# A change to a kernel

A Trainium2 kernel in Tile. Each change is traced through the code before it is run; then its result is given, and at the end why.

## The inputs

From the reference program:

~~~python
kernel_name = 'mk_adj_preln_d2_adj_512_cc55c8'
def setup_inputs(seed: int = 0):
    np.random.seed(seed)
    _w = jnp.asarray
    def _rec_inputs():
        import jax
        import jax.numpy as jnp
        _gk = jax.random.key(seed)
        x = -0.001547 + 1.001 * jax.random.normal(jax.random.fold_in(_gk, 1), (128, 128, 512), jnp.float32)
        _w = (1.0 + jnp.arange(128, dtype=jnp.float32)) ** -0.5
        _w = _w / _w.mean()
        _pij = jnp.clip(0.03125 * _w[:, None] * _w[None, :], 0.0, 1.0)
        _a = jax.random.uniform(jax.random.fold_in(_gk, 2), (128, 128)) < _pij
        _a = jnp.logical_or(_a, jnp.swapaxes(_a, -1, -2))
        _a = jnp.logical_or(_a, jnp.eye(128, dtype=bool))
        _af = _a.astype(jnp.float32)
        _af = _af * jax.random.uniform(jax.random.fold_in(_gk, 3), (128, 128), jnp.float32, 0.05, 0.237401)
        adj = _af
        return x, adj
    x, adj = _rec_inputs()
    def _L0_gnn_setup():
        import jax, jax.numpy as jnp
        import numpy as np
        key = jax.random.key(seed)
        k1, k2, k3, k4 = jax.random.split(key, 4)
        B, D, N = (4, 128, 512)
        scale = 1.0 / np.sqrt(2 * D)
        x = jax.random.normal(k1, (B, D, N), dtype=jnp.float32)
        W1 = jax.random.normal(k2, (D, D), dtype=jnp.float32) * scale
        W2 = jax.random.normal(k3, (D, D), dtype=jnp.float32) * scale
        b = jax.random.normal(k4, (D,), dtype=jnp.float32) * scale
        return {'x': x, 'W1': W1, 'W2': W2, 'b': b}
    _L0_gnn_all = _L0_gnn_setup()
    _L0_gnn_in = {k: v for k, v in _L0_gnn_all.items() if k in ('b', )}
    del _L0_gnn_all
    def _L1_gnn_setup():
        import jax, jax.numpy as jnp
        import numpy as np
        B, N, D = (4, 2048, 512)
        H, HD = (8, 64)
        key = jax.random.key(seed)
        ks = jax.random.split(key, 6)
        x = jax.random.normal(ks[0], (B, N, D), dtype=jnp.float32)
        adj = (jax.random.uniform(ks[1], (N, N)) < 0.1).astype(jnp.float32)
        adj = jnp.maximum(adj, jnp.eye(N, dtype=jnp.float32))
        s = 0.02
        Wq = jax.random.normal(ks[2], (D, H * HD), dtype=jnp.float32) * s
        Wk = jax.random.normal(ks[3], (D, H * HD), dtype=jnp.float32) * s
        Wv = jax.random.normal(ks[4], (D, H * HD), dtype=jnp.float32) * s
        bq = jnp.zeros((H * HD,), dtype=jnp.float32)
        bk = jnp.zeros((H * HD,), dtype=jnp.float32)
        bv = jnp.zeros((H * HD,), dtype=jnp.float32)
        return {'x': x, 'adj': adj, 'Wq': Wq, 'bq': bq, 'Wk': Wk, 'bk': bk, 'Wv': Wv, 'bv': bv}
    _L1_gnn_all = _L1_gnn_setup()
    _L1_gnn_in = {k: v for k, v in _L1_gnn_all.items() if k in ('Wq', 'bq', 'Wk', 'bk', 'Wv', 'bv', )}
    del _L1_gnn_all
    return {
        "x": x,
        "adj": adj,
        "L0_gnn_b": _L0_gnn_in["b"],
        "L1_gnn_Wq": _L1_gnn_in["Wq"],
        "L1_gnn_bq": _L1_gnn_in["bq"],
        "L1_gnn_Wk": _L1_gnn_in["Wk"],
        "L1_gnn_bk": _L1_gnn_in["bk"],
        "L1_gnn_Wv": _L1_gnn_in["Wv"],
        "L1_gnn_bv": _L1_gnn_in["bv"],
    }
~~~

## The kernel

This version passes the check below.

~~~python
from contextlib import ExitStack
import concourse.bass as bass
import concourse.tile as tile
from concourse import mybir
from concourse.masks import make_identity
from concourse._compat import with_exitstack
F32 = mybir.dt.float32
I32 = mybir.dt.int32
AF = mybir.ActivationFunctionType
ALU = mybir.AluOpType
AX = mybir.AxisListType
PSUM = bass.MemoryType.PSUM
P = 128
G = 4
H, HD = 8, 64
HE = HD + 1
NC = 4
Q = 32
NQ = P // Q
EPS = 1e-5
SUM_LO, SUM_HI = 1e-25, 1e25
def general(ctx, tc, x, b0_sb, bq_sb, bk_sb, bv_sb, W, adj_sb, adjT, ident, mhalf, out):
    nc = tc.nc
    B, D, N = x.shape
    sb = ctx.enter_context(tc.tile_pool(name="gen", bufs=1))
    ps = ctx.enter_context(tc.tile_pool(name="gen_ps", bufs=1, space=PSUM))
    mask = sb.tile([P, D], F32, name="g_mask")
    nc.vector.tensor_scalar(mask, adj_sb, 0.0, -1e9, op0=ALU.is_equal, op1=ALU.mult)
    mask_h = mask.unsqueeze(1).to_broadcast([P, H, D])
    with tc.For_i(0, B) as b:
        xt = sb.tile([P, N], F32, name="g_x")
        nc.sync.dma_start(xt, x[bass.ds(b, 1)].rearrange("b p n -> p (b n)"))
        st = sb.tile([P, 6], F32, name="g_st")
        mv = sb.tile([P, 2], F32, name="g_mv")
        nc.vector.bn_stats(st, xt)
        nc.vector.bn_aggr(mv, st)
        ve = sb.tile([P, 1], F32, name="g_ve")
        nc.vector.tensor_scalar_add(ve, mv[:, 1:2], EPS)
        rstd = sb.tile([P, 1], F32, name="g_rstd")
        nc.gpsimd.tensor_tensor(rstd, ve, mhalf, op=ALU.pow)
        hn = sb.tile([P, N], F32, name="g_hn")
        nc.vector.tensor_scalar(hn, xt, mv[:, 0:1], 0.0, op0=ALU.subtract, op1=ALU.max)
        nc.scalar.activation(hn, hn, AF.Copy, scale=rstd)
        ph = ps.tile([P, NC, D], F32, name="g_ph")
        for c in range(NC):
            nc.tensor.transpose(ph[:, c, :], hn[:, c * P : (c + 1) * P], ident)
        hT = sb.tile([P, NC, D], F32, name="g_hT")
        nc.scalar.copy(hT, ph)
        pa = ps.tile([P, N], F32, name="g_pa")
        nc.tensor.matmul(pa, adjT, hn, start=True, stop=True)
        amax = sb.tile([P, 1], F32, name="g_amax")
        nc.vector.reduce_max(amax, pa, axis=AX.X)
        c_sb = sb.tile([P, 1], F32, name="g_c")
        nc.vector.tensor_scalar(c_sb, amax, b0_sb, 0.0, op0=ALU.add, op1=ALU.max)
        qkT = []
        for name, bias, scale in (("q", bq_sb, HD ** -0.5), ("k", bk_sb, 1.0)):
            t = sb.tile([P, NC, D], F32, name=f"g_{name}T")
            for f in range(NC):
                pp = ps.tile([P, D], F32, name="g_pp")
                for c in range(NC):
                    nc.tensor.matmul(
                        pp, W[name][:, c, f * P : (f + 1) * P], hT[:, c, :],
                        start=(c == 0), stop=(c == NC - 1),
                    )
                nc.vector.tensor_scalar(
                    t[:, f, :], pp, bias[:, f : f + 1], scale, op0=ALU.add, op1=ALU.mult
                )
            qkT.append(t)
        pv = ps.tile([P, N], F32, name="g_pa")
        for c in range(NC):
            nc.tensor.matmul(
                pv, hT[:, c, :], W["v"][:, c, :], start=(c == 0), stop=(c == NC - 1)
            )
        v = sb.tile([P, N], F32, name="g_v")
        nc.vector.tensor_add(v, pv, bv_sb)
        psc = ps.tile([P, 2, NC, D], F32, name="g_psc")
        for f in range(NC):
            for j in range(2):
                r = slice(j * HD, (j + 1) * HD)
                nc.tensor.matmul(
                    psc[:, j, f, :], qkT[0][r, f, :], qkT[1][r, f, :], start=True, stop=True
                )
        w = sb.tile([P, H, D], F32, name="g_w")
        nc.vector.tensor_tensor(
            w, psc.rearrange("p j f d -> p (j f) d"), mask_h, op=ALU.add
        )
        nmax = sb.tile([P, H], F32, name="g_nmax")
        nc.vector.tensor_reduce(nmax, w, axis=AX.X, op=ALU.max, negate=True)
        ssum = sb.tile([P, H], F32, name="g_ssum")
        for h in range(H):
            nc.scalar.activation(
                w[:, h, :], w[:, h, :], AF.Exp, bias=nmax[:, h : h + 1],
                accum_out=ssum[:, h : h + 1],
            )
        rs = sb.tile([P, 2, NC], F32, name="g_rs")
        nc.vector.reciprocal(rs.rearrange("p j f -> p (j f)"), ssum)
        wT = sb.tile([P, H, D], F32, name="g_wT")
        for half in range(2):
            pw = ps.tile([P, NC, D], F32, name="g_ph")
            for f in range(NC):
                nc.tensor.transpose(pw[:, f, :], w[:, half * NC + f, :], ident)
            nc.vector.tensor_copy(wT[:, half * NC : (half + 1) * NC, :], pw)
        pav = ps.tile([P, NC, 2, HD], F32, name="g_pav")
        for j in range(2):
            for f in range(NC):
                h = 2 * f + j
                nc.tensor.matmul(
                    pav[:, f, j, :], wT[:, j * NC + f, :], v[:, h * HD : (h + 1) * HD],
                    start=True, stop=True,
                )
        o = sb.tile([P, NC, 2, HD], F32, name="g_o")
        nc.vector.tensor_tensor(
            o, pav,
            rs.rearrange("p j f -> p f j").unsqueeze(3).to_broadcast([P, NC, 2, HD]),
            op=ALU.mult,
        )
        y = sb.tile([P, N], F32, name="g_y")
        nc.vector.scalar_tensor_tensor(
            y, xt, c_sb, o.rearrange("p f j d -> p (f j d)"), op0=ALU.add, op1=ALU.add
        )
        nc.sync.dma_start(out[bass.ds(b, 1)].rearrange("b p n -> p (b n)"), y)
@with_exitstack
def tile_adj_preln_d2(
    ctx: ExitStack,
    tc: tile.TileContext,
    x: bass.AP,
    adj: bass.AP,
    b0: bass.AP,
    wq: bass.AP,
    bq: bass.AP,
    wk: bass.AP,
    bk: bass.AP,
    wv: bass.AP,
    bv: bass.AP,
    out: bass.AP,
):
    nc = tc.nc
    B, D, N = x.shape
    NG = B // G
    T = G * D
    HT2 = T // 2
    const = ctx.enter_context(tc.tile_pool(name="const", bufs=1))
    adj_sb = const.tile([P, D], F32, name="adj_sb")
    W = {n: const.tile([P, NC, N], F32, name=f"w{n}_sb") for n in "qkv"}
    WS = {n: const.tile([P, 4, 2, N // 2], F32, name=f"s{n}_sb") for n in "qkv"}
    b0_sb = const.tile([P, 1], F32, name="b0_sb")
    bq_sb = const.tile([P, NC], F32, name="bq_sb")
    bk_sb = const.tile([P, NC], F32, name="bk_sb")
    bv_sb = const.tile([P, N], F32, name="bv_sb")
    ident = const.tile([P, P], F32, name="ident")
    mhalf = const.tile([P, 1], F32, name="mhalf")
    adjT = const.tile([P, D], F32, name="adjT")
    live = const.tile([P, D], F32, name="live")
    RS = const.tile([P, B, H], F32, name="RS")
    ones = const.tile([P, 1], F32, name="ones")
    flag = const.tile([1, 1], I32, name="flag")
    V = const.tile([P, G, H, HE], F32, name="v")
    def fast(ctx):
        xpool = ctx.enter_context(tc.tile_pool(name="xpool", bufs=7))
        proj = ctx.enter_context(tc.tile_pool(name="proj", bufs=2))
        one = ctx.enter_context(tc.tile_pool(name="one", bufs=1))
        work = ctx.enter_context(tc.tile_pool(name="work", bufs=4))
        tmp = ctx.enter_context(tc.tile_pool(name="tmp", bufs=2))
        stat = ctx.enter_context(tc.tile_pool(name="stat", bufs=6))
        ps = ctx.enter_context(tc.tile_pool(name="ps", bufs=1, space=PSUM))
        CNT, w_of, O = [], {}, {}
        X, HN, TB, HT, HB, QT, KT, C, AMAX, WA, RSTD, NMR, PR = ({} for _ in range(13))
        def bank(k):
            return ps.tile([P, 512], F32, name=f"bk{k}")
        def x_of(b):
            return X[b // 2][:, b % 2, :]
        def load(p):
            X[p] = xpool.tile([P, 2, N], F32, name="xp")
            nc.sync.dma_start(X[p], x[2 * p : 2 * p + 2].rearrange("b p n -> p b n"))
        def load_w(eng, name, h):
            src = dict(q=wq, k=wk, v=wv)[name]
            eng.dma_start(
                W[name][:, 2 * h : 2 * h + 2, :],
                src[2 * h * P : (2 * h + 2) * P].rearrange("(c p) f -> p c f", p=P),
            )
        nc.vector.memset(mhalf, -0.5)
        nc.scalar.dma_start(adj_sb, adj)
        for p in range(2):
            X[p] = xpool.tile([P, 2, N], F32, name="xp")
        for i in range(G):
            (nc.scalar if i > 0 else nc.sync).dma_start(x_of(i), x[i])
        load_w(nc.sync, "q", 0)
        load_w(nc.sync, "q", 1)
        nc.scalar.activation(live[:, 0:1], mhalf, AF.Copy)
        for name in "kv":
            load_w(nc.sync, name, 0)
            load_w(nc.scalar, name, 1)
        nc.gpsimd.dma_start(b0_sb, b0.rearrange("(p o) -> p o", o=1))
        nc.gpsimd.dma_start(bq_sb, bq.rearrange("(c p) -> p c", p=P), allow_slow_non_contiguous=True)
        nc.gpsimd.dma_start(bk_sb, bk.rearrange("(c p) -> p c", p=P), allow_slow_non_contiguous=True)
        nc.gpsimd.dma_start(bv_sb, bv.rearrange("(o f) -> o f", o=1).to_broadcast([P, N]))
        for p in range(2, 5):
            load(p)
        make_identity(nc, ident)
        nc.gpsimd.memset(ones, 1.0)
        nc.gpsimd.memset(V[:, :, :, HD:HE], 1.0)
        pt = bank(0)
        nc.tensor.transpose(pt[:, :D], adj_sb, ident)
        nc.scalar.copy(adjT, pt[:, :D])
        live_h = live.unsqueeze(1).to_broadcast([P, NC, D])
        def norm(m):
            g, i = divmod(m, G)
            if i == 0:
                HT[g] = proj.tile([P, G, NC, D], F32, name="hT")
                AMAX[g] = stat.tile([P, G], F32, name="amax")
                C[g] = stat.tile([P, G], F32, name="c")
            HN[m] = work.tile([P, N], F32, name="hn")
            st = stat.tile([P, 6], F32, name="st")
            mv = stat.tile([P, 2], F32, name="mv")
            nc.vector.bn_stats(st, x_of(m))
            nc.vector.bn_aggr(mv, st)
            ve = stat.tile([P, 1], F32, name="ve")
            nc.vector.tensor_scalar_add(ve, mv[:, 1:2], EPS)
            rstd = RSTD[m] = stat.tile([P, 1], F32, name="rstd")
            nc.gpsimd.tensor_tensor(rstd, ve, mhalf, op=ALU.pow)
            nmr = NMR[m] = stat.tile([P, 1], F32, name="nmr")
            nc.gpsimd.tensor_scalar(nmr, mv[:, 0:1], rstd, -1.0, op0=ALU.mult, op1=ALU.mult)
        def norm_end(m):
            nc.scalar.activation(HN[m], x_of(m), AF.Relu, scale=RSTD[m], bias=NMR[m])
            if m >= G:
                add_bv(m)
        def add_bv(m):
            x_m = x_of(m)
            nc.gpsimd.tensor_tensor(x_m, x_m, bv_sb, op=ALU.add)
        def blocks(m):
            g, i = divmod(m, G)
            if i % 2 == 0:
                TB[g] = proj.tile([P, NQ, 2, NC, Q], F32, name="tb")
            nc.vector.transpose(
                TB[g][:, :, i % 2], HN[m].rearrange("p (c q n) -> p q c n", c=NC, q=NQ)
            )
        def move(m):
            g, i = divmod(m, G)
            if i % 2 == 1:
                for a in range(NQ):
                    for q in range(NQ):
                        nc.sync.dma_start(
                            HT[g][q * Q : (q + 1) * Q, i - 1 : i + 1, :, a * Q : (a + 1) * Q],
                            TB[g][a * Q : (a + 1) * Q, q],
                        )
        def transposes(m):
            g, i = divmod(m, G)
            ph = bank(3 + i % 2).rearrange("p (c d) -> p c d", c=NC)
            for c in range(NC):
                nc.tensor.transpose(ph[:, c], HN[m][:, c * P : (c + 1) * P], ident)
            nc.scalar.copy(HT[g][:, i], ph)
        def adjacency(m):
            g, i = divmod(m, G)
            pa = bank(5 + i % 2)
            nc.tensor.matmul(pa, adjT, HN[m], start=True, stop=True)
            nc.vector.reduce_max(AMAX[g][:, i : i + 1], pa, axis=AX.X)
            if i == G - 1:
                nc.vector.tensor_scalar(C[g], AMAX[g], b0_sb, 0.0, op0=ALU.add, op1=ALU.max)
        def h_quarters(g):
            t = HT[g]
            hs = proj.tile([P, 4, 2, 2, D], F32, name="hs")
            HB[g] = dict(
                b11=t[:, 0:2, 0:2], b12=t[:, 2:4, 0:2], b21=t[:, 0:2, 2:4], b22=t[:, 2:4, 2:4],
                **{f"t{k + 1}": hs[:, k] for k in range(4)},
            )
        def h_sum(g, k):
            o, a, b = ("t1 b12 b11", "t2 b22 t1", "t3 b22 b12", "t4 b21 t2")[k].split()
            if k == 0:
                h_quarters(g)
            nc.vector.tensor_sub(HB[g][o], HB[g][a], HB[g][b])
        def weight_sum(eng, n, k):
            if k == 0:
                w = W[n]
                WA[n] = dict(
                    a11=w[:, 0:2, 0:HT2], a21=w[:, 0:2, HT2:N],
                    a12=w[:, 2:4, 0:HT2], a22=w[:, 2:4, HT2:N],
                    **{f"s{j + 1}": WS[n][:, j] for j in range(4)},
                )
            o, a, op, b = ("s1 a21 + a22", "s2 s1 - a11", "s3 a11 - a21", "s4 a12 - s2")[k].split()
            eng.tensor_tensor(
                WA[n][o], WA[n][a], WA[n][b], op=ALU.add if op == "+" else ALU.subtract
            )
        def weight_sums(eng, n):
            for k in range(4):
                weight_sum(eng, n, k)
        class Products:
            def __init__(self, g, n):
                self.g, self.n = g, n
                if n == "q":
                    QT[g] = one.tile([P, NC, T], F32, name="qT")
                elif n == "k":
                    KT[g] = one.tile([P, NC, T], F32, name="kT")
            def dst(self, f, t):
                if self.n == "v":
                    return V[:, 2 * t : 2 * t + 2, 4 * f : 4 * f + 4, 0:HD]
                o = (QT if self.n == "q" else KT)[self.g]
                return o[:, 2 * f : 2 * f + 2, t * HT2 : (t + 1) * HT2]
            def view(self, ap):
                return ap.rearrange("p r (h d) -> p r h d", d=HD) if self.n == "v" else ap
            def mm(self, bank, a, b, first=False):
                a, b = WA[self.n][a], HB[self.g][b]
                for r in range(2):
                    for c in range(2):
                        if self.n == "v":
                            lhs, rhs = b[:, r, c], a[:, c]
                        else:
                            lhs, rhs = a[:, c, r * P : (r + 1) * P], b[:, :, c]
                        nc.tensor.matmul(
                            bank[:, r, :], lhs, rhs,
                            start=first and r == 0 and c == 0, stop=r == 1 and c == 1,
                            skip_group_check=True,
                        )
            def bank(self, k):
                return bank(k).rearrange("p (r n) -> p r n", r=2)
            def biased(self, out, bank, f):
                if self.n == "v":
                    nc.scalar.copy(out, self.view(bank))
                    return
                bias = bq_sb if self.n == "q" else bk_sb
                for r in range(2):
                    nc.scalar.activation(
                        out[:, r], bank[:, r], AF.Identity,
                        bias=bias[:, 2 * f + r : 2 * f + r + 1],
                    )
            def add(self, out, bank, more):
                nc.vector.tensor_tensor(out, self.view(bank), self.view(more), op=ALU.add)
            def p1(self):
                self.a = self.bank(0)
                self.mm(self.a, "a11", "b11", True)
                self.pf = [tmp.tile([P, 2, HT2], F32, name="p1a")]
                if self.n == "v":
                    nc.scalar.copy(self.pf[0], self.a)
                    self.pf.append(self.pf[0])
                else:
                    self.pf.append(tmp.tile([P, 2, HT2], F32, name="p1b"))
                    for f in range(2):
                        self.biased(self.pf[f], self.a, f)
            def p6(self):
                self.b = self.bank(1)
                self.mm(self.b, "s2", "t2", True)
                self.u2 = tmp.tile([P, 2, HT2], F32, name="u2")
                nc.vector.tensor_tensor(self.u2, self.b, self.pf[0], op=ALU.add)
            def p2(self):
                self.mm(self.a, "a12", "b21")
                self.biased(self.dst(0, 0), self.a, 0)
            def p7(self):
                self.mm(self.b, "s3", "t3")
                self.u3 = tmp.tile([P, 2, HT2], F32, name="u3", bufs=1)
                nc.vector.tensor_tensor(self.u3, self.b, self.pf[1], op=ALU.add)
            def p5(self):
                self.c = self.bank(2)
                self.mm(self.c, "s1", "t1", True)
                self.add(self.dst(1, 1), self.c, self.u3)
            def p4(self):
                self.mm(self.b, "a22", "t4")
                self.add(self.dst(1, 0), self.b, self.pf[1])
            def p3(self):
                self.mm(self.c, "s4", "b22")
                self.add(self.dst(0, 1), self.c, self.u2)
        def plain_q(t, f):
            if t == 0 and f == 0:
                QT[0] = one.tile([P, NC, T], F32, name="qT")
            h = HT[0][:, 2 * t : 2 * t + 2]
            pq = bank(2 * t + f).rearrange("p (r n) -> p r n", r=2)
            for r in range(2):
                for c in range(NC):
                    nc.tensor.matmul(
                        pq[:, r, :], W["q"][:, c, (2 * f + r) * P : (2 * f + r + 1) * P],
                        h[:, :, c], start=r == 0 and c == 0, stop=r == 1 and c == NC - 1,
                        skip_group_check=True,
                    )
            for r in range(2):
                k = 2 * f + r
                nc.scalar.activation(
                    QT[0][:, k, t * HT2 : (t + 1) * HT2], pq[:, r], AF.Identity,
                    bias=bq_sb[:, k : k + 1],
                )
        def spare_tile():
            t = proj.tile([P, NQ, 2, NC, Q], F32, name="tb")
            return t.rearrange("p a i c r -> p (a i c r)")
        def scores(g):
            for i in range(G):
                psc = [bank(2 * i + j).rearrange("p (f d) -> p f d", f=NC) for j in range(2)]
                for f in range(NC):
                    for j in range(2):
                        r = slice(j * HD, (j + 1) * HD)
                        nc.tensor.matmul(
                            psc[j][:, f, :],
                            KT[g][r, f, i * D : (i + 1) * D],
                            QT[g][r, f, i * D : (i + 1) * D],
                            start=True, stop=True,
                        )
                w = w_of[g * G + i] = work.tile([P, 2, NC, D], F32, name="w")
                for j in range(2):
                    nc.scalar.activation(w[:, j], psc[j], AF.Exp, scale=HD ** -0.5)
        def mask(eng, b, j):
            w = w_of[b]
            eng.tensor_tensor(w[:, j], w[:, j], live_h, op=ALU.mult)
        def apply(g, n_last=G):
            o = O[g] = one.tile([P, G, N], F32, name="o")
            parts = []
            for i in range(G):
                b = g * G + i
                w = w_of.pop(b)
                if i % n_last == 0:
                    last = bank(7 if i == 0 else 0)
                main = bank(3 + i)
                for h in range(H):
                    pav, c = (main, h * HE) if h < H - 1 else (last, i % n_last * HE)
                    for k in range(2):
                        r = slice(k * HD, (k + 1) * HD)
                        nc.tensor.matmul(
                            pav[r, c : c + HE], w[:, h % 2, h // 2, r], V[:, i, h, :],
                            start=True, stop=True,
                        )
                parts.append((
                    main[:, 0 : 7 * HE].rearrange("p (h e) -> p h e", e=HE),
                    RS[:, b, 0:7],
                    o[:, i, 0 : 7 * HD].rearrange("p (h d) -> p h d", d=HD),
                ))
                if i % n_last == n_last - 1:
                    i0 = i + 1 - n_last
                    parts.append((
                        last[:, 0 : n_last * HE].rearrange("p (i e) -> p i e", e=HE),
                        RS[:, b + 1 - n_last : b + 1, 7],
                        o[:, i0 : i + 1, 7 * HD : N],
                    ))
            for po, rs, oo in parts:
                nc.vector.reciprocal(rs, po[:, :, HD])
                nc.vector.tensor_tensor(
                    oo, po[:, :, 0:HD],
                    rs.unsqueeze(2).to_broadcast([P, rs.shape[1], HD]), op=ALU.mult,
                )
        def residual(b, eng=nc.vector):
            g, i = divmod(b, G)
            y = O[g][:, i]
            x_b, c_b = x_of(b), C[g][:, i : i + 1]
            if eng is nc.vector:
                eng.scalar_tensor_tensor(y, x_b, c_b, y, op0=ALU.add, op1=ALU.add)
            else:
                nc.scalar.activation(x_b, x_b, AF.Identity, bias=c_b)
                eng.tensor_tensor(y, x_b, y, op=ALU.add)
            nc.sync.dma_start(out[b], y)
        def count(b0, b1):
            r = RS[:, b0:b1].rearrange("p b h -> p (b h)")
            ok = (spare_tile() if b0 == 0 else live)[:, 0 : (b1 - b0) * H]
            cnt = const.tile([P, 1], F32, name=f"cnt{len(CNT)}")
            CNT.append(cnt)
            nc.vector.tensor_single_scalar(ok, r, SUM_LO, op=ALU.is_ge)
            nc.vector.scalar_tensor_tensor(
                ok, r, SUM_HI, ok, op0=ALU.is_le, op1=ALU.mult, accum_out=cnt
            )
        def next_norms(m):
            return {
                1: [(norm, m)], 2: [(norm_end, m), (norm, m + 1)], 4: [(norm_end, m + 1)],
                6: [(blocks, m)], 7: [(blocks, m + 1), (move, m + 1)],
                8: [(adjacency, m)], 9: [(norm, m + 2)],
                10: [(adjacency, m + 1), (norm_end, m + 2)],
                11: [(norm, m + 3)], 12: [(norm_end, m + 3)], 13: [(blocks, m + 2)],
                14: [(blocks, m + 3), (move, m + 3)],
                17: [(adjacency, m + 2)], 19: [(adjacency, m + 3)],
            }
        with tc.manual_schedule():
            for m in range(G):
                norm(m)
                norm_end(m)
                if m in (1, 2):
                    transposes(m - 1)
            nc.vector.tensor_single_scalar(live, adjT, 0.0, op=ALU.not_equal)
            for m in (2, 3):
                adjacency(m - 2)
                transposes(m)
            adjacency(2)
            adjacency(3)
            weight_sums(nc.gpsimd, "v")
            plain_q(0, 0)
            plain_q(0, 1)
            weight_sums(nc.vector, "k")
            for k in range(4):
                h_sum(0, k)
            norm(G)
            norm_end(G)
            norm(G + 1)
            norm_end(G + 1)
            plain_q(1, 0)
            blocks(G)
            blocks(G + 1)
            move(G + 1)
            plain_q(1, 1)
            k = Products(0, "k")
            more = {
                0: [(adjacency, G), (norm, G + 2), (norm_end, G + 2)],
                1: [(norm, G + 3), (norm_end, G + 3), (blocks, G + 2)],
                2: [(adjacency, G + 1)], 3: [(blocks, G + 3), (move, G + 3)],
                4: [(adjacency, G + 2)], 5: [(adjacency, G + 3)],
            }
            for s, p in enumerate((k.p1, k.p6, k.p2, k.p7, k.p5, k.p4, k.p3)):
                p()
                for f, m in more.get(s, ()):
                    f(m)
            weight_sums(nc.gpsimd, "q")
            for m in range(G):
                add_bv(m)
            for g in range(NG):
                b = g * G
                if g > 0:
                    apply(g - 1)
                scores(g)
                v = Products(g, "v")
                if g + 1 < NG:
                    q, k = [Products(g + 1, n) for n in "qk"]
                    part = (
                        v.p1, v.p6, v.p2, v.p7, v.p5, v.p4, q.p1, v.p3, q.p6, q.p2, q.p7, q.p5,
                        q.p4, k.p1, q.p3, k.p6, k.p2, k.p7, k.p5, k.p4, k.p3,
                    )
                else:
                    part = (v.p1, v.p6, v.p2, v.p7, v.p5, v.p4, v.p3)
                todo = {s: [] for s in range(len(part))}
                def add(s, *what):
                    todo[s].append(what)
                if g + 1 < NG:
                    if g > 0:
                        for i in range(G):
                            residual(b - G + i)
                    for k in range(4):
                        add((0, 3, 5, 8)[k] if g > 0 or k == 3 else 3 + k, h_sum, g + 1, k)
                    if g + 2 < NG:
                        for s, l in next_norms(b + 2 * G).items():
                            for what in l:
                                add(s, *what)
                    else:
                        add(4, count, 0, b)
                    for k, s in enumerate(range(12, 20)):
                        add(s, mask, nc.gpsimd, b + k // 2, k % 2)
                    if g + 2 < NG:
                        add(0, load, 2 * g + 5)
                    if g + 3 < NG:
                        add(10, load, 2 * g + 6)
                else:
                    for k, s in enumerate((0, 0, 0, 1, 2, 2, 3, 4)):
                        add(s, mask, nc.vector, b + k // 2, k % 2)
                    for i, s in enumerate((0, 1, 2, 3)):
                        add(s, residual, b - G + i)
                for s, p in enumerate(part):
                    p()
                    for f, *args in todo[s]:
                        f(*args)
            g = NG - 1
            apply(g, 2)
            count(B - 2 * G, B)
            for i in range(G):
                residual(g * G + i, nc.gpsimd if i < 2 else nc.vector)
            pc = bank(1)
            for k in range(2):
                nc.tensor.matmul(pc[0:1, 0:1], CNT[k], ones, start=k == 0, stop=k == 1)
            nc.scalar.copy(flag, pc[0:1, 0:1])
    with ExitStack() as c:
        fast(c)
    n_ok = nc.values_load(flag[0:1, 0:1])
    with tc.If(n_ok != B * D * H):
        with ExitStack() as c:
            general(c, tc, x, b0_sb, bq_sb, bk_sb, bv_sb, W, adj_sb, adjT, ident, mhalf, out)
_INS = [
    "x", "adj", "L0_gnn_b", "L1_gnn_Wq", "L1_gnn_bq", "L1_gnn_Wk", "L1_gnn_bk",
    "L1_gnn_Wv", "L1_gnn_bv",
]
_OUTS = [((128, 128, 512), "float32")]
def kernel(**inputs):
    import numpy as _np
    import concourse.bacc as _bacc
    import concourse.tile as _tile
    from concourse import mybir as _mybir
    from concourse.bass_utils import run_bass_kernel_spmd as _run
    nc = _bacc.Bacc("TRN2", target_bir_lowering=False, num_devices=1)
    arrays, args = {}, []
    for name in _INS:
        a = _np.ascontiguousarray(inputs[name])
        arrays[f"in_{name}_dram"] = a
        args.append(nc.dram_tensor(f"in_{name}_dram", a.shape, _mybir.dt.from_np(a.dtype), kind="ExternalInput").ap())
    for i, (shape, dtype) in enumerate(_OUTS):
        dt = _mybir.dt.from_np(_np.dtype(dtype))
        args.append(nc.dram_tensor(f"out_{i}_dram", shape, dt, kind="ExternalOutput").ap())
    with _tile.TileContext(nc) as tc:
        tile_adj_preln_d2(tc, *args)
    r = _run(nc, [arrays], core_ids=[0])
    got = tuple(r.results[0][f"out_{i}_dram"] for i in range(len(_OUTS)))
    return got[0]
~~~

## The check

Each version is built for the chip and then run in the instruction-level simulator with its race detector on. The run must end, and the outputs must be finite and agree with the reference within bounds. A version can fail by a data race, a semaphore race, a deadlock, NaN or inf, wrong values, a read of memory that it has not written, or a refusal by the build. The simulator fills memory that was never written with NaN and refuses most reads of bytes that still belong to an earlier tile. Tile gives a tile its slot at its first write; tiles of one tag take their slots in the order in which the code first writes them, while other ready work may be reordered; a deadlock over slots is found when the kernel is built.

## Change 1, to the kernel above

~~~diff
--- before.py
+++ after.py
@@ -143,6 +143,7 @@
     adj_sb = const.tile([P, D], F32, name="adj_sb")
     W = {n: const.tile([P, NC, N], F32, name=f"w{n}_sb") for n in "qkv"}
     WS = {n: const.tile([P, 4, 2, N // 2], F32, name=f"s{n}_sb") for n in "qkv"}
+    WB = {n: const.tile([P, 2, 4, P], F32, name=f"b{n}_sb") for n in "qkv"}
     b0_sb = const.tile([P, 1], F32, name="b0_sb")
     bq_sb = const.tile([P, NC], F32, name="bq_sb")
     bk_sb = const.tile([P, NC], F32, name="bk_sb")
@@ -164,7 +165,7 @@
         stat = ctx.enter_context(tc.tile_pool(name="stat", bufs=6))
         ps = ctx.enter_context(tc.tile_pool(name="ps", bufs=1, space=PSUM))
         CNT, w_of, O = [], {}, {}
-        X, HN, TB, HT, HB, QT, KT, C, AMAX, WA, RSTD, NMR, PR = ({} for _ in range(13))
+        X, HN, TB, HT, HB, H2, QT, KT, C, AMAX, WA, RSTD, NMR, PR = ({} for _ in range(14))
         def bank(k):
             return ps.tile([P, 512], F32, name=f"bk{k}")
         def x_of(b):
@@ -209,7 +210,7 @@
                 HT[g] = proj.tile([P, G, NC, D], F32, name="hT")
                 AMAX[g] = stat.tile([P, G], F32, name="amax")
                 C[g] = stat.tile([P, G], F32, name="c")
-            HN[m] = work.tile([P, N], F32, name="hn")
+            HN[m] = work.tile([P, N], F32, name="hn", bufs=3)
             st = stat.tile([P, 6], F32, name="st")
             mv = stat.tile([P, 2], F32, name="mv")
             nc.vector.bn_stats(st, x_of(m))
@@ -251,7 +252,7 @@
             nc.scalar.copy(HT[g][:, i], ph)
         def adjacency(m):
             g, i = divmod(m, G)
-            pa = bank(5 + i % 2)
+            pa = bank(7)
             nc.tensor.matmul(pa, adjT, HN[m], start=True, stop=True)
             nc.vector.reduce_max(AMAX[g][:, i : i + 1], pa, axis=AX.X)
             if i == G - 1:
@@ -268,6 +269,24 @@
             if k == 0:
                 h_quarters(g)
             nc.vector.tensor_sub(HB[g][o], HB[g][a], HB[g][b])
+        def h_blocks(g, k):
+            if k == 0:
+                H2[g] = one.tile([P, 2, 4, D], F32, name="h2")
+            b, t = HB[g]["t4 b22".split()[k]].rearrange("p t c d -> p c t d"), H2[g][:, k]
+            nc.vector.tensor_sub(t[:, 0:2], b[:, :, 1], b[:, 0])
+            nc.vector.tensor_sub(t[:, 2], b[:, 1, 1], t[:, 0])
+            nc.vector.tensor_sub(t[:, 3], b[:, 1, 0], t[:, 2])
+        def weight_blocks(eng, n):
+            for k in range(2):
+                a = WA[n]["a22 s4".split()[k]].rearrange("p c (o f) -> p o c f", o=2)
+                s = WB[n][:, k]
+                for o, x, op, y in (
+                    (s[:, 0], a[:, 1, 0], ALU.add, a[:, 1, 1]),
+                    (s[:, 2], s[:, 0], ALU.subtract, a[:, 0, 0]),
+                    (s[:, 1], a[:, 0, 0], ALU.subtract, a[:, 1, 0]),
+                    (s[:, 3], a[:, 0, 1], ALU.subtract, s[:, 2]),
+                ):
+                    eng.tensor_tensor(o, x, y, op=op)
         def weight_sum(eng, n, k):
             if k == 0:
                 w = W[n]
@@ -286,6 +305,7 @@
         class Products:
             def __init__(self, g, n):
                 self.g, self.n = g, n
+                self.k0 = 3 if n == "q" else 0
                 if n == "q":
                     QT[g] = one.tile([P, NC, T], F32, name="qT")
                 elif n == "k":
@@ -311,7 +331,7 @@
                             skip_group_check=True,
                         )
             def bank(self, k):
-                return bank(k).rearrange("p (r n) -> p r n", r=2)
+                return bank(self.k0 + k).rearrange("p (r n) -> p r n", r=2)
             def biased(self, out, bank, f):
                 if self.n == "v":
                     nc.scalar.copy(out, self.view(bank))
@@ -327,19 +347,18 @@
             def p1(self):
                 self.a = self.bank(0)
                 self.mm(self.a, "a11", "b11", True)
-                self.pf = [tmp.tile([P, 2, HT2], F32, name="p1a")]
+                self.u = tmp.tile([P, 2, 2, HT2], F32, name="u")
                 if self.n == "v":
+                    self.pf = [self.u[:, 0]] * 2
                     nc.scalar.copy(self.pf[0], self.a)
-                    self.pf.append(self.pf[0])
                 else:
-                    self.pf.append(tmp.tile([P, 2, HT2], F32, name="p1b"))
+                    self.pf = [tmp.tile([P, 2, HT2], F32, name="p1a", bufs=1), self.u[:, 0]]
                     for f in range(2):
                         self.biased(self.pf[f], self.a, f)
             def p6(self):
                 self.b = self.bank(1)
                 self.mm(self.b, "s2", "t2", True)
-                self.u2 = tmp.tile([P, 2, HT2], F32, name="u2")
-                nc.vector.tensor_tensor(self.u2, self.b, self.pf[0], op=ALU.add)
+                nc.vector.tensor_tensor(self.u[:, 1], self.b, self.pf[0], op=ALU.add)
             def p2(self):
                 self.mm(self.a, "a12", "b21")
                 self.biased(self.dst(0, 0), self.a, 0)
@@ -351,12 +370,58 @@
                 self.c = self.bank(2)
                 self.mm(self.c, "s1", "t1", True)
                 self.add(self.dst(1, 1), self.c, self.u3)
+            def p43(self):
+                a = [WA[self.n][k].rearrange("p c (o f) -> p o c f", o=2) for k in ("a22", "s4")]
+                b = [HB[self.g][k].rearrange("p t c d -> p c t d") for k in ("t4", "b22")]
+                s, t = WB[self.n], H2[self.g]
+                scr = bank(6).rearrange("p (m k d) -> p m k d", m=2, k=2)
+                def blk(x):
+                    if self.n == "v":
+                        return x.rearrange("p t (o d) -> p o t d", o=2)
+                    return x.rearrange("p o (t d) -> p o t d", t=2)
+                def mm(out, w, h, start=False):
+                    lhs, rhs = (h, w) if self.n == "v" else (w, h)
+                    nc.tensor.matmul(
+                        out, lhs, rhs, start=start, stop=True, skip_group_check=True
+                    )
+                bc = [blk(self.b), blk(self.c)]
+                u = self.u.rearrange(
+                    "p k t (o d) -> p k o t d" if self.n == "v" else "p k o (t d) -> p k o t d",
+                    d=D,
+                )
+                def m1(k):
+                    mm(scr[:, 0, k], a[k][:, 0, 0], b[k][:, 0, 0], start=k == 0)
+                def m2(k):
+                    mm(bc[k][:, 0, 0], a[k][:, 0, 1], b[k][:, 1, 0])
+                def m3(k):
+                    mm(bc[k][:, 0, 1], s[:, k, 3], b[k][:, 1, 1])
+                def m4(k):
+                    mm(bc[k][:, 1, 0], a[k][:, 1, 1], t[:, k, 3])
+                def m5(k):
+                    mm(scr[:, 1, k], s[:, k, 0], t[:, k, 0])
+                def m6(k):
+                    mm(scr[:, 0, k], s[:, k, 2], t[:, k, 2])
+                def m7(k):
+                    mm(scr[:, 0, k], s[:, k, 1], t[:, k, 1])
+                def more(to, what):
+                    nc.vector.tensor_tensor(to, to, what, op=ALU.add)
+                m1(0), m1(1), m5(0), m5(1)
+                more(u[:, :, 0, 0], scr[:, 0])
+                m2(0), m3(0), m6(0), m6(1)
+                more(u[:, :, 0, 1], scr[:, 0])
+                m4(0), m2(1), m3(1), m4(1), m7(0), m7(1)
+                for o in range(2):
+                    more(u[:, :, o, 1], scr[:, 1])
+                for t_ in range(2):
+                    more(u[:, :, 1, t_], scr[:, 0])
+                self.add(self.dst(1, 0), self.b, self.u[:, 0])
+                self.add(self.dst(0, 1), self.c, self.u[:, 1])
             def p4(self):
                 self.mm(self.b, "a22", "t4")
                 self.add(self.dst(1, 0), self.b, self.pf[1])
             def p3(self):
                 self.mm(self.c, "s4", "b22")
-                self.add(self.dst(0, 1), self.c, self.u2)
+                self.add(self.dst(0, 1), self.c, self.u[:, 1])
         def plain_q(t, f):
             if t == 0 and f == 0:
                 QT[0] = one.tile([P, NC, T], F32, name="qT")
@@ -452,13 +517,12 @@
             )
         def next_norms(m):
             return {
-                1: [(norm, m)], 2: [(norm_end, m), (norm, m + 1)], 4: [(norm_end, m + 1)],
-                6: [(blocks, m)], 7: [(blocks, m + 1), (move, m + 1)],
-                8: [(adjacency, m)], 9: [(norm, m + 2)],
-                10: [(adjacency, m + 1), (norm_end, m + 2)],
-                11: [(norm, m + 3)], 12: [(norm_end, m + 3)], 13: [(blocks, m + 2)],
-                14: [(blocks, m + 3), (move, m + 3)],
-                17: [(adjacency, m + 2)], 19: [(adjacency, m + 3)],
+                1: [(norm, m)], 2: [(norm_end, m)],
+                6: [(norm, m + 1)], 7: [(norm_end, m + 1)], 8: [(blocks, m), (adjacency, m)],
+                9: [(norm, m + 2)],
+                12: [(blocks, m + 1), (move, m + 1), (norm_end, m + 2), (adjacency, m + 1)],
+                13: [(norm, m + 3)], 14: [(norm_end, m + 3), (adjacency, m + 2), (blocks, m + 2)],
+                15: [(blocks, m + 3), (move, m + 3)], 16: [(adjacency, m + 3)],
             }
         with tc.manual_schedule():
             for m in range(G):
@@ -498,48 +562,50 @@
                 p()
                 for f, m in more.get(s, ()):
                     f(m)
+            weight_blocks(nc.gpsimd, "v")
             weight_sums(nc.gpsimd, "q")
+            weight_blocks(nc.gpsimd, "q")
             for m in range(G):
                 add_bv(m)
+            weight_blocks(nc.gpsimd, "k")
             for g in range(NG):
                 b = g * G
                 if g > 0:
                     apply(g - 1)
                 scores(g)
-                v = Products(g, "v")
-                if g + 1 < NG:
-                    q, k = [Products(g + 1, n) for n in "qk"]
-                    part = (
-                        v.p1, v.p6, v.p2, v.p7, v.p5, v.p4, q.p1, v.p3, q.p6, q.p2, q.p7, q.p5,
-                        q.p4, k.p1, q.p3, k.p6, k.p2, k.p7, k.p5, k.p4, k.p3,
-                    )
-                else:
-                    part = (v.p1, v.p6, v.p2, v.p7, v.p5, v.p4, v.p3)
+                part = []
+                for p in [Products(g, "v")] + [Products(g + 1, n) for n in "qk" if g + 1 < NG]:
+                    part += p.p1, p.p6, p.p2, p.p7, p.p5, p.p43
                 todo = {s: [] for s in range(len(part))}
                 def add(s, *what):
                     todo[s].append(what)
+                if g == 0:
+                    for k in range(2):
+                        h_blocks(0, k)
                 if g + 1 < NG:
                     if g > 0:
                         for i in range(G):
                             residual(b - G + i)
-                    for k in range(4):
-                        add((0, 3, 5, 8)[k] if g > 0 or k == 3 else 3 + k, h_sum, g + 1, k)
+                    for k, s in enumerate((0, 2, 3, 7)):
+                        add(s, h_sum, g + 1, k)
+                    for k, s in enumerate((8, 9)):
+                        add(s, h_blocks, g + 1, k)
                     if g + 2 < NG:
                         for s, l in next_norms(b + 2 * G).items():
                             for what in l:
                                 add(s, *what)
                     else:
-                        add(4, count, 0, b)
-                    for k, s in enumerate(range(12, 20)):
+                        add(6, count, 0, b)
+                    for k, s in enumerate((9, 10, 11, 12, 13, 14, 15, 16)):
                         add(s, mask, nc.gpsimd, b + k // 2, k % 2)
                     if g + 2 < NG:
                         add(0, load, 2 * g + 5)
                     if g + 3 < NG:
-                        add(10, load, 2 * g + 6)
+                        add(8, load, 2 * g + 6)
                 else:
-                    for k, s in enumerate((0, 0, 0, 1, 2, 2, 3, 4)):
+                    for k, s in enumerate((0, 0, 0, 1, 2, 2, 3, 3)):
                         add(s, mask, nc.vector, b + k // 2, k % 2)
-                    for i, s in enumerate((0, 1, 2, 3)):
+                    for i, s in enumerate((0, 1, 2, 5)):
                         add(s, residual, b - G + i)
                 for s, p in enumerate(part):
                     p()
~~~

### Trace

1. The hunks in order.
- `WB`: three const tiles `[P,2,4,P]`, 4096 B per partition each.
- `H2` dict, 14 names from 14 dicts.
- `hn` goes from 4 slots to 3.
- `adjacency` moves from banks 5 and 6 to bank 7.
- `h_blocks` adds the tag `h2` (pool `one`, 4096 B). `weight_blocks` writes `WB`.
- `Products`: `q` uses banks 3 to 5, the others 0 to 2. `p1` and `p6` replace tags `p1b` and `u2` with `u` `[P,2,2,HT2]` (2 slots); `p1a` drops to 1 slot.
- `p43` replaces `p4` then `p3` in the loop, with scratch bank 6.
- `next_norms`, the part list and the `todo` steps are retimed.

2. Space, in bytes per partition. Const: W 24576, WS 24576, WB 12288, V 8320, RS 4096, bv 2048, four 512 tiles (adj_sb, ident, adjT, live) 2048, eight tiny tiles at 32 each 256; together 78208. xpool 7×4096 = 28672. proj: hT 16384, tb 8192, hs 16384 = 40960. one: qT, kT, o at 8192 and h2 4096 = 28672. work: hn 6144, w 16384 = 22528. tmp: u 8192, p1a 2048, u3 2048 = 12288. stat: 7 tags × 6 × 32 = 1344. The sum is 212672. The Trainium skill's SBUF page gives about 208 KiB usable, 212992 B. It fits by at most 320 B; any hidden builder constant must fit into that.

3. Is the second-level algebra right? With `a[:, o, c]` and `b[:, c, t]`, `weight_blocks` gives s0 = A21+A22 = S1, s2 = S1−A11 = S2, s1 = A11−A21 = S3, s3 = A12−S2 = S4. In `h_blocks`, `b[:, :, 1] - b[:, 0]` gives entry 0 = B12−B11 = T1 and entry 1 = B22−B12 = T3; entry 2 = B22−T1 = T2; entry 3 = B21−T2 = T4. Then m1 = P1, m2 = A12·B21, m3 = S4·B22, m4 = A22·T4, m5 = S1·T1, m6 = S2·T2, m7 = S3·T3, which are the seven Winograd products.

4. Sums in `p43`. `u[0,0]` gains P1 while block (0,0) of the bank gains P2: C11. `scr[0]` grows to P1+P6, added to `u[0,1]`; P5 is added later and P3 is in the bank: C12. After m7 `scr[0]` is P1+P6+P7, added to both `u[1,t]`; `u[1,1]` also gains P5 and block (1,0) has P4. All four blocks are right. Index k=0 goes with `self.b` and `u[:,0]`, k=1 with `self.c` and `u[:,1]`.

5. First level: `u[:,0]` is P1 with the f=1 bias, read unmodified by `p7` for `u3`, then corrected in `p43` and added to `self.b` for `dst(1,0)`. `u[:,1]` is P6 plus the f=0 bias copy, going to `dst(0,1)`. For "v" both prefixes are the same half, read by `p6` and `p7` before `p43` modifies it. The v view `p t (o d) -> p o t d` matches an output whose partitions are tokens, and `mm` swaps lhs and rhs there. Values agree.

6. PSUM bits. Only `m1(0)` has `start=True` on bank 6; it clears the bank's bits over all four quadrants. `m1(1)`, `m5(0)`, `m5(1)` then find clear bits on disjoint columns and overwrite; `m6`, `m7` find set bits and add. In banks b and c every column was written by `p6` and `p5`, so m2 to m4 add. The PSUM page's rule of `first_mm` once per shared bank is kept. Reads of `scr` between m5 and m6 are of half of a tile whose bank accesses Tile orders; the hardware allows a synchronised read of a partial sum.

7. Operands: each `more` has one PSUM and one SBUF input on VectorE; `weight_blocks` on gpsimd touches SBUF only; h2 work on VectorE is SBUF only. Shapes `[P,2,128]` agree on both sides. `dst(1,0)` for v takes `[P,2,4,64]` from both views.

8. Producers before readers. In a middle group: h_sum at steps 0, 2, 3, 7; h_blocks at 8 and 9; q.p6 at 7 needs t2 (2), q.p7 at 9 needs t3 (3), q.p43 at 11 needs t4 (7) and H2 (9). v.p43 at step 5 uses H2[g], made in the previous group, or before the parts for g=0. H2[g+1] is first written at 8, after the last reader of H2[g] at 5, so one slot suffices. The startup k product still runs `p4`, `p3`. The WB tiles for v, q, k are all written before the loop, after their s4.

9. Other slots. HT[g+2] is first written by `move(m+1)` at 12, after v.p43 at 5. tb: the first pair is moved at 12, the second at 15. `u` third use (k.p1, step 12) follows v.p43. `p1a`: k.p1 follows q.p6. Loads at 0 and 8 reuse x tiles whose residuals precede the parts. Masks end at 16, or 3 in the last group, before `apply`. The last residual is at 5, the last index of that six-part list.

10. hn with three slots, main loop: HN[m] is finished at 8 (`blocks`, `adjacency`), HN[m+3] is first written at 14. At startup, HN[7] is written at s=1 after `adjacency(G)` at s=0 and `blocks(G)` earlier. These are in code order.

11. hn at the very start: `norm_end(3)` is the fourth write and needs the slot of HN[0], whose last reader `adjacency(0)` stands after that loop in the code. Is it a cycle? ScalarE would hold at `norm_end(3)`. TensorE's queue up to there is the adj transpose, `transposes(0)`, `transposes(1)`, then `adjacency(0)`, which needs adjT, HN[0] and bank 7. adjT and HN[0] come from ScalarE work earlier than `norm_end(3)`, and bank 7 has no earlier user; the HT copies of transposes 0 and 1 also precede it. `transposes(2)` comes after `adjacency(0)` on TensorE. So engine queues have no cycle, and ready work on the other engines may pass the stalled write. It fails only if `manual_schedule` places instructions in one strict global order; its definition is left out.

12. Banks: scores and apply finish with banks 0 to 7 before parts reuse them in code order. Bank 6 is touched inside the parts only by `p43`, bank 7 only by `adjacency`; each new tile follows the old one's last reader, so Tile can release it.

13. Weighing: arithmetic, bits, bank reuse and loop slots close. The riskiest access is the first write of HN[3] in `norm_end(3)`, closed by `adjacency(m - 2)` following `transposes(1)` on TensorE with no dependence on HN[3]. The narrow space margin is second. The forecast is a pass, with a build-time slot deadlock as the main alternative.

Verdict before the run: it passes the check (chance of passing: 69 in 100).

### Result

The version deadlocked.

~~~text
DeadlockException: Deadlock detected!
Tile bv_sb_67 (needed by I-436, InstTensorTensor from kernel.py::289) is waiting for a slot of tag 'bv_sb' (without tag= or offset=, a tile's tag is its name) of pool 'const' (bufs=1); all of that tag's slots are held by bv_sb_71.
If the tiles on a line above must be live at the same time, raise bufs= for their tag or give some of them another tag.
  line 649, in kernel: with _tile.TileContext(nc) as tc:
~~~

## Trying a fix

The message names two tiles of tag `bv_sb` in pool `const`, which has `bufs=1`: `bv_sb_67` waits and `bv_sb_71` holds the slot. The new `WB` line names its tiles `f"b{n}_sb"`, so "q", "k", "v" give `bq_sb`, `bk_sb`, `bv_sb`, the names of the three bias tiles. A tile without `tag=` or `offset=` takes its name as tag. The DMA into the bias `bv_sb` comes first and takes the only slot. Line 289, the `eng.tensor_tensor` of `weight_blocks(nc.gpsimd, "v")`, then needs that slot for `WB["v"]`, while `add_bv` and `general` still read the bias after it. The "q" and "k" pairs clash likewise. Both tiles of each pair must live together, so a repair needs distinct tags or more slots; one new name pattern separates all three, and `bufs=2` would size each bias slot to 4096 B.

~~~diff
--- before.py
+++ after.py
@@ -144,5 +144,5 @@
     W = {n: const.tile([P, NC, N], F32, name=f"w{n}_sb") for n in "qkv"}
     WS = {n: const.tile([P, 4, 2, N // 2], F32, name=f"s{n}_sb") for n in "qkv"}
-    WB = {n: const.tile([P, 2, 4, P], F32, name=f"b{n}_sb") for n in "qkv"}
+    WB = {n: const.tile([P, 2, 4, P], F32, name=f"wb{n}_sb") for n in "qkv"}
     b0_sb = const.tile([P, 1], F32, name="b0_sb")
     bq_sb = const.tile([P, NC], F32, name="bq_sb")
~~~

The names `wbq_sb`, `wbk_sb` and `wbv_sb` match no other printed tile name, so each const tile has its own slot. Separate slots add 2112 B to the colliding layout (2048 for `bv_sb`, 32 each for `bq_sb` and `bk_sb`), giving 212672 of about 212992 B. The narrow space margin is the main risk. A later slot fault could also have been hidden, but the three-slot `hn` and the six-part steps recount in order. A pass is likely. Chance of passing: 85 in 100.

The patched version passed the check.

The run confirms that distinct names let the build finish, that the layout fits, and that the check passes; the patched version was not run on a chip. The patch cures the fault for the check. It adds no order and gives up no part of the change. The `wbq_sb` and `wbk_sb` names were not tested apart from `wbv_sb`, and no further name clash shows in the printed code.

## Why change 1 failed

The deciding rule comes from the message: without `tag=` or `offset=`, a tile's tag is its name, and `const` has one slot per tag. A tile still to be read cannot give up its slot. Before the change, the prefixes `w` and `s` of the f-string names kept those weight tiles apart from the bias tiles, so each bias had its tag to itself.

On a chip. The build stops while the instructions are being ordered, so no program exists and nothing reaches a chip.

The trace in hindsight. Step 1 recorded "three const tiles" for `WB` and left out their names. No later step visited `name=f"b{n}_sb"`. Expanding it over "qkv" and comparing it with `name="bv_sb"` a few lines below would have shown the shared tag.

Step 2 assumed separate slots and added WB 12288 and bv 2048 apart. Under shared tags the larger tile sets each slot, so the failing version needs 2048 + 32 + 32 = 2112 B less, 210560 B. The 212672 B sum fits the patched version, which was built.

Step 8's "The WB tiles for v, q, k are all written before the loop" holds only for the order of the code, because the write of `WB["v"]` never gets its slot.

Step 13 did name a slot deadlock as the main alternative, but over `hn` in `norm_end(3)`. The patched version keeps the three `hn` slots and the printed order, with `adjacency(0)` after `norm_end(3)`, and it builds and passes. Step 11's conclusion that this order has no cycle therefore holds.

To carry over. When a change adds tiles without `tag=` to a pool, expand every name, those from an f-string too, and compare it with the tags already in that pool. Tiles of one tag share its `bufs` slots, which is at fault when more of them must live at once than there are slots.
